# A change to a kernel

A Trainium2 kernel in raw Bass for eight cores. Each change is traced through the code before it is run; then its result is given, and at the end why.

## The inputs

From the reference program:

~~~python
kernel_name = 'mk_seq_preln_d1_jaxref_1024_2306a2'
def setup_inputs(seed: int = 0):
    np.random.seed(seed)
    _w = jnp.asarray
    def _L0_attn_setup():
        import jax, jax.numpy as jnp
        import numpy as np
        B, T, D, H = (1, 4096, 1024, 16)
        DK = D // H
        SCALE = 1.0 / float(np.sqrt(DK))
        NEG = -1000000000.0
        key = jax.random.key(seed)
        k1, k2, k3 = jax.random.split(key, 3)
        x = jax.random.normal(k1, (B, T, D), dtype=jnp.float32)
        Wqkv = jax.random.normal(k2, (3 * D, D), dtype=jnp.float32) * 0.02
        Wout = jax.random.normal(k3, (D, D), dtype=jnp.float32) * 0.02
        return {'x': x, 'Wqkv': Wqkv, 'Wout': Wout}
    _L0_attn_in = _L0_attn_setup()
    def _L0_ffn_setup():
        import jax, jax.numpy as jnp
        import numpy as np
        B, S, D = (4, 1024, 1024)
        NH, DH = (16, 64)
        FF = 4096
        NE = 8
        OUT = 1024
        def _scaled(k, shape, scale=0.02):
            return jax.random.normal(k, shape, jnp.float32) * scale
        def _layer_norm(x, g, b):
            m = x.mean(-1, keepdims=True)
            v = x.var(-1, keepdims=True)
            return (x - m) * jax.lax.rsqrt(v + 1e-05) * g + b
        def _rel_shift(x):
            b, h, q, k = x.shape
            x = jnp.pad(x, ((0, 0), (0, 0), (0, 0), (1, 0)))
            return x.reshape(b, h, k + 1, q)[:, :, 1:, :].reshape(b, h, q, k)
        ks = jax.random.split(jax.random.key(seed), 12)
        return {'x': jax.random.normal(ks[0], (B, S, D), jnp.float32), 'Wqkv': _scaled(ks[1], (D, 3 * D)), 'Wo': _scaled(ks[2], (D, D)), 'Wr': _scaled(ks[3], (D, D)), 'u_bias': _scaled(ks[4], (NH, DH)), 'v_bias': _scaled(ks[5], (NH, DH)), 'ln1_g': jnp.ones((D,), jnp.float32), 'ln1_b': jnp.zeros((D,), jnp.float32), 'Wff1': _scaled(ks[6], (D, FF)), 'bff1': jnp.zeros((FF,), jnp.float32), 'Wff2': _scaled(ks[7], (FF, D)), 'bff2': jnp.zeros((D,), jnp.float32), 'ln2_g': jnp.ones((D,), jnp.float32), 'ln2_b': jnp.zeros((D,), jnp.float32), 'Wg': _scaled(ks[8], (D, NE)), 'We1': _scaled(ks[9], (NE, D, FF)), 'be1': jnp.zeros((NE, FF), jnp.float32), 'We2': _scaled(ks[10], (NE, FF, D)), 'be2': jnp.zeros((NE, D), jnp.float32), 'ln3_g': jnp.ones((D,), jnp.float32), 'ln3_b': jnp.zeros((D,), jnp.float32), 'Wout': _scaled(ks[11], (D, OUT))}
    _L0_ffn_in = _L0_ffn_setup()
    _d = {
        "L0_attn_x": _L0_attn_in["x"],
        "L0_attn_Wqkv": _L0_attn_in["Wqkv"],
        "L0_attn_Wout": _L0_attn_in["Wout"],
        "L0_ffn_Wqkv": _L0_ffn_in["Wqkv"],
        "L0_ffn_Wo": _L0_ffn_in["Wo"],
        "L0_ffn_Wr": _L0_ffn_in["Wr"],
        "L0_ffn_u_bias": _L0_ffn_in["u_bias"],
        "L0_ffn_v_bias": _L0_ffn_in["v_bias"],
        "L0_ffn_ln1_g": _L0_ffn_in["ln1_g"],
        "L0_ffn_ln1_b": _L0_ffn_in["ln1_b"],
        "L0_ffn_Wff1": _L0_ffn_in["Wff1"],
        "L0_ffn_bff1": _L0_ffn_in["bff1"],
        "L0_ffn_Wff2": _L0_ffn_in["Wff2"],
        "L0_ffn_bff2": _L0_ffn_in["bff2"],
        "L0_ffn_ln2_g": _L0_ffn_in["ln2_g"],
        "L0_ffn_ln2_b": _L0_ffn_in["ln2_b"],
        "L0_ffn_Wg": _L0_ffn_in["Wg"],
        "L0_ffn_We1": _L0_ffn_in["We1"],
        "L0_ffn_be1": _L0_ffn_in["be1"],
        "L0_ffn_We2": _L0_ffn_in["We2"],
        "L0_ffn_be2": _L0_ffn_in["be2"],
        "L0_ffn_ln3_g": _L0_ffn_in["ln3_g"],
        "L0_ffn_ln3_b": _L0_ffn_in["ln3_b"],
        "L0_ffn_Wout": _L0_ffn_in["Wout"],
    }
    _x0 = _d["L0_attn_x"]
    _d["L0_attn_x"] = jax.random.normal(jax.random.fold_in(jax.random.key(seed), 1), (8, 2048, 1024), dtype=_x0.dtype)
    del _x0
    return _d
~~~

## The kernel

This version passes the check below. Parts that the changes do not touch are left out, as marked.

~~~python
import numpy as np
import ml_dtypes
import concourse.bass as bass
import concourse.mybir as mybir
from concourse.bass_utils import run_bass_kernel_spmd
F32 = mybir.dt.float32
BF16 = mybir.dt.bfloat16
U8 = mybir.dt.uint8
I32 = mybir.dt.int32
AF = mybir.ActivationFunctionType
ALU = mybir.AluOpType
AX = mybir.AxisListType
# ... lines 13 to 15 left out
NE = 8
EPS = 1e-5
SCALE = 0.125
NB = 15
EMIN = float(np.exp(np.float32(-10.0)))
EMAX = float(np.exp(np.float32(10.0)))
KB = 1024
BASE = 16512
def host_consts(T):
# ... lines 25 to 27 left out
    pe = np.concatenate([np.sin(sinu), np.cos(sinu)], axis=1).astype(np.float32)
    peT = np.ascontiguousarray(pe.T).astype(ml_dtypes.bfloat16)
    ident = np.eye(128, dtype=ml_dtypes.bfloat16)
    tri = np.tril(np.ones((128, 128), dtype=np.uint8), k=-1)
    down8 = np.broadcast_to(8.0 - np.arange(8, dtype=np.float32), (128, 8)).copy()
# ... lines 33 to 39 stand in the diff
    rc = np.broadcast_to(np.concatenate(f).astype(np.float32), (128, 688))
    rc = np.concatenate([rc, np.arange(128, dtype=np.float32)[:, None]], axis=1)
    um = np.concatenate([np.triu(np.ones((128, 128)), k=1), np.ones((128, 128))], axis=1)
    return np.ascontiguousarray(rc), um.astype(ml_dtypes.bfloat16)
# ... lines 44 to 49 left out
class Ctx:
    def __init__(self, T):
        self.T, self.TT, self.TC, self.NTC = T, T // 128, T // 512, T // 256
        nc = self.nc = bass.Bass("TRN2", target_bir_lowering=False)
        self.pe, self.ve, self.sc, self.gp, self.sy = (
            nc.tensor, nc.vector, nc.scalar, nc.gpsimd, nc.sync)
# ... lines 56 to 77 left out
        for nm in ("g1", "b1", "g2", "b2", "g3", "b3"):
# ... lines 79 to 84 left out
        s["bd"] = [nc.dram_tensor(f"bd{h}", [T * T], BF16, kind="Internal").ap()
                   for h in range(NH)]
        for nm, shape, dt in [("x2", [T, D], F32), ("lnx2", [T, D], F32),
                              ("h1", [T, D], F32), ("h2", [T, D], F32),
# ... lines 89 to 102 stand in the diff
            ("ident", [128, 128], BF16),
            ("tri", [128, 128], U8), ("down8", [128, 8], F32),
            ("uv", [128, 16], F32), ("wg", [128, NE * 8], BF16),
# ... lines 106 to 111 stand in the diff
            ("nmra", [128, 1], F32), ("rstda", [128, 1], F32),
            ("bn12b", [128, 12], F32), ("mvb", [128, 2], F32),
# ... lines 114 to 120 left out
    def psv(self, bank, off, *dims):
        return bass.AP(self.PS, bank * 512 + off, [[4096, 128]] + [list(d) for d in dims])
    def here(self, name, shape, dt):
        t = self.nc.alloc_sbuf_tensor_at(name, shape, dt, offset=self.top)
        n = int(np.prod(shape[1:])) * {F32: 4, I32: 4, BF16: 2, U8: 1}[dt]
        self.top += (n + 31) // 32 * 32
        assert self.top <= 229368, (name, self.top)
# ... lines 128 to 137 stand in the diff
        self.b, self.k = b, {"plain": 4, "gained": 5, "copied": 6}[kind]
        if before:
            self.v, self.v0 = before.v, before.v0 + before.k * b.TT
            self.s, self.s0 = before.s, before.s0 + b.TT
# ... lines 142 to 145 left out
    def done(self, i):
# ... lines 147 to 156 left out
        c, ve, v, sx = self.b.c, self.b.ve, self.v, "ab"[i % 2]
# ... lines 158 to 162 left out
    def scale(self, i, src=None, out=None, g=None, bias=None):
        c, ve, v, sx = self.b.c, self.b.ve, self.v, "ab"[i % 2]
# ... lines 165 to 175 left out
    def cast(self, i, out_bf, src):
        self.b.ve.wait_ge(self.v, self.f32(i))
        self.b.ve.tensor_copy(out_bf, src).then_inc(self.v, 1)
def transposes(pe, psb, src, ident):
    for c in range(8):
        last = pe.matmul(psb[:, c * 128:(c + 1) * 128], src[:, c * 128:(c + 1) * 128],
# ... lines 182 to 190 left out
        b.top = b.arena
# ... lines 192 to 197 left out
        for nm in ("ident", "tri", "down8", "uv", "bff1c"):
# ... lines 199 to 207 left out
    def pool(self):
        b = self.b
        b.gp.dma_start(out=b.c["wg"][:, :],
                       in_=bass.AP(b.i["fWg"].tensor, 0, [[8, 128], [1024, 8], [1, 8]])
                       ).then_inc(self.wg, 16)
# ... lines 213 to 217 left out
class Qkv:
    UNITS = 24
    def __init__(self, b, name, off, before=None):
        self.b = b
        b.top = off
# ... lines 223 to 233 left out
    def pool_weights(self, src, pace=None):
# ... lines 235 to 242 left out
    def pe_unit(self, tc, k):
        b, pe = self.b, self.b.pe
        U = self.u0 + tc * self.UNITS + k
# ... lines 246 to 250 left out
        for dc in range(8):
# ... lines 252 to 254 left out
            else:
                tt, half = 4 * tc + (k - 16) // 2, k % 2
# ... lines 257 to 259 left out
            mm = pe.matmul(b.ps[U % 4], w, x, start=(dc == 0), stop=(dc == 7))
        mm.then_inc(self.mm, 1)
    def place(self, tc, k):
# ... lines 263 to 265 left out
        tt, half = 4 * tc + (k - 16) // 2, k % 2
        return blocks(self.VA, tt * 1040 + half * 8 * 65, [65, 8], [1, 64])
    def act_unit(self, tc, k):
        U = self.u0 + tc * self.UNITS + k
# ... lines 270 to 272 left out
    def dve_unit(self, tc, k):
        U = self.u0 + tc * self.UNITS + k
# ... lines 275 to 279 left out
    def over(self, eng):
        n = self.u0 + self.b.TC * self.UNITS
        eng.wait_ge(self.mm, n)
        eng.wait_ge(self.on_act, n // 2)
        eng.wait_ge(self.on_dve, n // 2)
        eng.wait_ge(self.ones, 2 if self.u0 else 1)
# ... lines 286 to 290 left out
        self.W = b.here("aWqkvT", [128, 8 * 3 * D], BF16)
# ... lines 292 to 297 left out
    def pool(self):
        self.pool_weights(self.b.i["aWqkvT"], lambda j: self.x_landed(self.b.gp, j + 1))
# ... lines 300 to 303 left out
        for tt in range(b.TT):
# ... lines 305 to 310 left out
        for tt in range(4):
# ... lines 312 to 327 left out
        for tt in range(4):
# ... lines 329 to 349 left out
        for tt in range(1, 4):
# ... lines 351 to 365 left out
        ve = self.b.ve
# ... lines 367 to 379 left out
        self.W = b.here("fqkv", [128, 8 * 3 * D], BF16)
    def pool(self):
        self.prev.prev.over(self.b.gp)
        self.pool_weights(self.b.i["fWqkv"])
# ... lines 384 to 399 left out
class Attention:
    CHUNKS, RING = 8, 3
    def __init__(self, b, name, prev, q, off, before=None, bd=None):
        self.b, self.prev, self.bd = b, prev, bd
        self.QT, self.KT, self.VA = q.QT, q.KT, q.VA
        b.top = off
        self.P = [b.here(f"{name}P{s}", [128, b.TT * 1024], BF16) for s in range(2)]
# ... lines 407 to 453 left out
    def bank_free(self, eng, use):
# ... lines 455 to 457 left out
        kind, i = self.uses[r - 2]
# ... lines 459 to 464 left out
    def fill_total(self, f):
        F = self.fills()
        return sum(16 * (2 if F[i][1] < F[i][0] // 8 else 8) for i in range(f % self.RING, f + 1,
                                                                         self.RING))
    def sp(self):
        if not self.bd:
            return
        b, T = self.b, self.b.T
        self.bd.over(b.sy)
        F = self.fills()
        for f, (g, kc) in enumerate(F):
            tcc, hp = divmod(g, 8)
            if f >= self.RING:
                g0, kc0 = F[f - self.RING]
                b.sy.wait_ge(self.s_mm, 2 * (self.m0 + self.step_of[g0, 4 * kc0 + 3]) + 2)
            for h in range(2):
                src, dst = b.s["bd"][2 * hp + h].tensor, self.sh[f % self.RING][h]
# ... lines 482 to 506 left out
    def pe_scores(self, g, sc):
        b, T, pe = self.b, self.b.T, self.b.pe
# ... lines 509 to 515 left out
        for h in range(2):
# ... lines 517 to 521 left out
            mm = pe.matmul(b.ps[2 * (m % 3) + h][:, c0:512],
# ... lines 523 to 526 left out
        if self.bd:
# ... lines 528 to 530 left out
            for h in range(2):
                for j in range(c0 // 128, 4):
                    at = j * 512 + (sc % 4) * 128
                    mm = pe.matmul(b.ps[2 * (m % 3) + h][:, j * 128:(j + 1) * 128],
# ... lines 535 to 541 left out
        tt, head = 4 * tcc + j, 2 * hp + h
# ... lines 543 to 545 left out
        last = self.step_of[g, tt]
# ... lines 547 to 585 left out
        for half in range(2):
# ... lines 587 to 596 left out
        b, T = self.b, self.b.T
# ... lines 598 to 605 left out
    def dve_probabilities(self, m, g, sc):
        b, ve, P = self.b, self.b.ve, self.P[g % 2]
# ... lines 608 to 622 left out
        b, ve = self.b, self.b.ve
# ... lines 624 to 642 left out
    def over(self, eng):
        eng.wait_ge(self.t_ev, self.t0 + self.b.TT)
class Project:
    def __init__(self, b, name, prev, ctxT, res, gains, off, before=None):
        self.b, self.name, self.prev, self.ctxT = b, name, prev, ctxT
        self.res, self.gains, self.n0 = res, gains, b.TT if before else 0
        b.top = off
# ... lines 650 to 660 left out
        self.w_ld = b.sem("o_w_ld")
# ... lines 662 to 666 left out
        b.gp.dma_start(out=blocks(self.W, 0, [D, 8], [1, D]),
                       in_=bass.AP(src.tensor, 0, [[D, 128], [128 * D, 8], [1, D]])
                       ).then_inc(self.w_ld, 16)
# ... lines 670 to 683 left out
        for it in range(b.TT + 2):
# ... lines 685 to 693 left out
    def pe_project(self, tt):
# ... lines 695 to 697 left out
        for half in range(2):
            for dc in range(8):
                mm = pe.matmul(b.ps[(n % 2) * 2 + half],
# ... lines 701 to 705 left out
        b, ve = self.b, self.b.ve
        self.prev.over(ve)
        for it in range(b.TT + 2):
# ... lines 709 to 725 left out
        b.top = w_at
        self.W = b.here("o1W", [128, 8 * D], BF16)
        b.top = lnx2_at
# ... lines 729 to 731 left out
    def pool(self):
        self.prev.prev.over(self.b.gp)
        self.pool_weights(self.b.i["aWoutT"])
# ... lines 735 to 737 left out
        for tt in range(3):
            self.sp_load(tt)
        for tt in range(b.TT):
# ... lines 741 to 750 left out
        for tt in range(b.TT):
# ... lines 752 to 776 left out
    def over(self, eng):
        TT = self.b.TT
        eng.wait_ge(self.t_ev, TT)
        for j in range(3):
            eng.wait_ge(self.sm_st[j], 16 * len(range(j, TT, 3)))
        for j in range(2):
            eng.wait_ge(self.lf_st[j], 16 * len(range(j, TT, 2)))
# ... lines 784 to 789 left out
        b.top = w_at
        self.W = b.here("o2W", [128, 8 * D], BF16)
# ... lines 792 to 794 left out
    def pool(self):
        self.prev.over(self.b.gp)
        self.pool_weights(self.b.i["fWo"])
# ... lines 798 to 802 left out
        for tt in range(3):
            self.sp_load(tt)
        for tt in range(b.TT):
# ... lines 806 to 811 left out
        for tt in range(b.TT - 2, b.TT):
# ... lines 813 to 823 left out
        for tt in range(b.TT):
# ... lines 825 to 836 left out
        ve, n = self.b.ve, self.n0 + tt
# ... lines 838 to 848 left out
    def over(self, eng):
        TT = self.b.TT
        eng.wait_ge(self.t_ev, self.n0 + TT)
        for j in range(3):
            eng.wait_ge(self.hT_st[j], 16 * len(range(j, TT, 3)))
        for j in range(2):
            eng.wait_ge(self.lf_st[j], 16 * len(range(j, self.n0 + TT, 2)))
class Relative:
    RING = 3
    def __init__(self, b, prev, consts, w_at, off):
        self.b, self.prev, self.consts = b, prev, consts
        b.top = w_at
        self.Wr = b.here("Wr", [128, 8 * D], BF16)
        pe0 = b.here("s_pe0", [128, 8 * 512], BF16)
        b.top = off
# ... lines 864 to 866 left out
        after = b.top
        b.top = at
        self.qv = [b.here(f"qv{j}", [128, b.T], BF16) for j in range(2)]
        b.top = after
        self.bst = [[b.here(f"bst{h}{j}", [128, b.T], BF16) for j in range(self.RING)]
                    for h in range(2)]
        self.w_ld = b.sem("rl_w_ld")
# ... lines 874 to 888 left out
    def pool(self):
        b = self.b
        self.prev.prev.over(b.gp)
        b.gp.dma_start(out=blocks(self.Wr, 0, [D, 8], [1, D]),
                       in_=bass.AP(b.i["fWr"].tensor, 0, [[D, 128], [128 * D, 8], [1, D]])
                       ).then_inc(self.w_ld, 16)
# ... lines 895 to 917 left out
    def pe(self):
        b, T, TC, pe = self.b, self.b.T, self.b.TC, self.b.pe
        self.prev.over(pe)
        pe.wait_ge(self.w_ld, 16)
        for i in range(8 * TC):
# ... lines 923 to 927 left out
            for dc in range(8):
                mm = pe.matmul(b.ps[i % 4],
# ... lines 930 to 935 left out
        for n, (u, p) in enumerate(self.pairs):
# ... lines 937 to 943 left out
            for lo in range(c0 // 512 * 512, c1, 512):
                a = max(c0, lo)
                for h in range(2):
                    r0, bank = 64 * h, 4 * h + 2 * (n % 2) + (lo - c0 // 512 * 512) // 512
                    mm = pe.matmul(b.ps[bank][:, a - lo:512],
# ... lines 949 to 958 left out
    def act(self):
# ... lines 960 to 966 left out
        for n, (u, p) in enumerate(self.pairs):
# ... lines 968 to 970 left out
            dst, src = self.scores(n, 0)
            b.sc.activation(dst, src, AF.Copy).then_inc(self.b_act, 1)
    def dve(self):
        b, ve = self.b, self.b.ve
# ... lines 975 to 982 left out
        for n, (u, p) in enumerate(self.pairs):
# ... lines 984 to 987 left out
            if p == 0 and u >= self.RING:
                ve.wait_ge(self.b_st[1][u % self.RING], 16 * (u // self.RING))
            dst, src = self.scores(n, 1)
            ve.tensor_copy(dst, src).then_inc(self.b_dve, 1)
    def dve_queries(self, hp):
# ... lines 993 to 995 left out
        b.ve.tensor_scalar(self.qv[hp % 2][:, :], self.prev.QT[:, hp * b.T: (hp + 1) * b.T],
                           b.c["uv"][:, 8 + hp: 9 + hp], None, ALU.add, ALU.bypass
                           ).then_inc(self.qv_ok, 1)
    def over(self, eng):
        for h in range(2):
# ... lines 1001 to 1029 stand in the diff
    def __init__(self, b, prev, consts, off):
        self.b, self.prev, self.consts = b, prev, consts
        b.top = off
        self.hid_at = b.top
        self.hid = b.here("hidT", [128, 32 * 256], BF16)
        self.hw = [b.here(f"hw{j}", [128, 8 * 256], BF16) for j in range(2)]
        self.moe_at = b.top
        b.top += 15 * KB
        self.ring_at = b.top
        self.ring = [b.here(f"W{j}", [128, 8192], BF16) for j in range(self.RING)]
        self.sel = b.here("sel", [NE, 16 * 128], BF16)
        self.be2 = b.here("be2b", [NE, D], BF16)
        b.top = self.moe_at + 15 * KB + 16 * KB
# ... lines 1043 to 1048 left out
        self.rc = b.here("rcs", [128, 689], F32)
        self.um = b.here("ums", [128, 256], BF16)
        assert b.top <= self.moe_at + 15 * KB + 48 * KB
        self.w_ld = [b.sem(f"f_w_ld{j}") for j in range(self.RING)]
# ... lines 1053 to 1055 left out
        self.up_mm, self.relu, self.dn_mm, self.dn_ev = (
            b.sem("f_up_mm"), b.sem("f_relu"), b.sem("f_dn_mm"), b.sem("f_dn_ev"))
# ... lines 1058 to 1061 left out
        self.gv, self.gexp, self.gate_st = b.sem("f_gate"), b.sem("f_gexp"), b.sem("f_gate_st")
        self.be_ld = b.sem("f_be_ld")
        self.ln = Ln(b, "copied", prev.ln)
    def slot(self, L):
        return (L + 3) % self.RING
# ... lines 1067 to 1073 stand in the diff
        b.gp.dma_start(out=self.weights(L)[:, :],
                       in_=bass.AP(src, (L % 4) * 128 * 8192, [[8192, 128], [1, 8192]])
                       ).then_inc(self.w_ld[self.slot(L)], 16)
    def pool_first(self):
        for L in range(6):
            self.b.gp.wait_ge(self.prev.p_ev, self.prev.n0 + 1 + 2 * L)
            self.load(L)
    def pool(self):
        b = self.b
        self.prev.over(b.gp)
        for L in range(6, 8):
            self.load(L)
        b.gp.dma_start(out=self.be2[:, :], in_=b.i["be2"]).then_inc(self.be_ld, 16)
    def sp(self):
# ... lines 1088 to 1091 left out
        for t, nm in ((self.g, "g2"), (self.bias, "b2"), (self.bf2, "bff2r")):
            b.sy.dma_start(out=t[:, :], in_=b.i[nm]).then_inc(self.g_ld, 16)
# ... lines 1094 to 1109 left out
        b.sy.dma_start(out=bass.AP(b.s["gates"].tensor, 0, [[b.TT, 128], [1, b.TT]]),
                       in_=b.c["gate"][:, :]).then_inc(self.gate_st, 16)
# ... lines 1112 to 1121 left out
        for t2 in range(2):
# ... lines 1123 to 1133 left out
        for fc in sorted(self.PIECES):
# ... lines 1135 to 1138 left out
        for fc in range(32):
# ... lines 1140 to 1147 left out
    def up(self, fc, W, hw):
        for dc in range(8):
            at = dc * 1024 + (fc % 8) * 128
            mm = self.b.pe.matmul(self.b.ps[fc % 2][:, 0:256], W[:, at: at + 128],
                                  hw[:, dc * 256: dc * 256 + 256],
                                  start=(dc == 0), stop=(dc == 7))
        return mm
    def down(self, fc, i, W, first=0):
        t2, dh = divmod(i, 2)
        at = (fc % 8) * 1024 + dh * 512
        return self.b.pe.matmul(
            self.b.ps[4 + i][:, :], self.hid[:, fc * 256 + t2 * 128: fc * 256 + t2 * 128 + 128],
            W[:, at: at + 512], start=(fc == first), stop=(fc == 31))
    def pe_down(self, u):
        pe = self.b.pe
        pe.wait_ge(self.relu, u * 32 + 32)
        for i in range(4):
            if u:
                pe.wait_ge(self.dn_ev, (u - 1) * 4 + i + 1)
            for fc in range(32):
                if u == 0 and i == 0 and fc % 8 == 0:
                    self.loaded(pe, 4 + fc // 8)
                mm = self.down(fc, i, self.weights(4 + fc // 8))
            mm.then_inc(self.dn_mm, 1)
    def pe_piece(self, u, fc):
        b, pe = self.b, self.b.pe
        kind, t2 = self.PIECES[fc]
# ... lines 1175 to 1180 left out
        else:
# ... lines 1182 to 1184 left out
            for dc in range(8):
                mm = pe.matmul(b.ps[3][:, 0:8], self.ht[t2][:, dc * 128:(dc + 1) * 128],
# ... lines 1187 to 1214 left out
        b, ve = self.b, self.b.ve
# ... lines 1216 to 1227 left out
        b, ve = self.b, self.b.ve
        u, t2 = divmod(ti, 2)
# ... lines 1230 to 1241 left out
        ve = self.b.ve
        u, t2 = divmod(ti, 2)
# ... lines 1244 to 1252 left out
        ve = self.b.ve
# ... lines 1254 to 1258 left out
        b, ve, v, c = self.b, self.b.ve, self.gv, self.b.c
# ... lines 1260 to 1265 left out
        ve.reduce_max(gm, lg, axis=AX.X).then_inc(v, 1)
# ... lines 1267 to 1273 left out
        ve.reduce_max(gm, ge, axis=AX.X).then_inc(v, 1)
# ... lines 1275 to 1277 left out
    def over(self, eng):
        NTC = self.b.NTC
        eng.wait_ge(self.gv, 7 * self.b.TT)
        eng.wait_ge(self.dn_mm, 4 * NTC)
        eng.wait_ge(self.relu, 32 * NTC)
        for j in range(2):
            eng.wait_ge(self.h2_st[j], 16 * NTC)
            eng.wait_ge(self.hb_st[j], 16 * NTC)
class Route:
    THR8, TRI8, THR16, JC, I128, I32, TI, P = 0, 64, 128, 384, 512, 640, 672, 688
    def __init__(self, b, dense):
        self.b, self.dense = b, dense
        b.top = dense.hid_at
# ... lines 1291 to 1294 left out
        self.t128 = [b.here(f"rt128{j}", [128, 128], F32) for j in range(3)]
# ... lines 1296 to 1304 stand in the diff
        b, pe, oh, um = self.b, self.b.pe, self.b.c["oh"], self.dense.um
        self.dense.over(pe)
        pe.wait_ge(self.dense.rc_ld, 32)
        for ti in range(16):
            mm = pe.matmul(b.ps[1][:, 0:8], um[:, 128:256], oh[:, ti * 8: ti * 8 + 8],
                           start=(ti == 0), stop=(ti == 15))
        mm.then_inc(self.mm, 1)
        pe.matmul(b.ps[0][:, 0:128], um[:, 0:128], oh[:, 0:128], start=True, stop=False)
        for s in range(1, 16):
            mm = pe.matmul(b.ps[0][:, s * 8:128], um[:, 128:256], oh[:, 0:128 - s * 8],
                           start=False, stop=(s == 15))
        mm.then_inc(self.mm, 1)
        pe.wait_ge(self.v, 37)
        for ti in range(16):
            mm = pe.matmul(b.ps[2][:, 0:64], self.Q[:, ti * 128: ti * 128 + 128],
                           self.K[:, ti * 64: ti * 64 + 64], start=(ti == 0), stop=(ti == 15))
        mm.then_inc(self.mm, 1)
    def dve(self):
        b, ve, v, c, rc = self.b, self.b.ve, self.v, self.b.c, self.dense.rc
# ... lines 1324 to 1350 left out
        ve.tensor_scalar(c["idxw"][:, :], self.ix[:, :], rc[:, self.P:self.P + 1], None, ALU.add,
                         ALU.bypass).then_inc(v, 1)
# ... lines 1353 to 1373 left out
        ve.scalar_tensor_tensor(self.q[:, :], self.kr[:, :], -128.0, self.rsel[:, :], ALU.mult,
                                ALU.add).then_inc(v, 1)
        ve.wait_ge(v, 17)
        ve.scalar_tensor_tensor(c["slot"][:, :], self.k[:, :], 128.0, self.q[:, :], ALU.mult,
                                ALU.add).then_inc(v, 1)
        ve.tensor_tensor(view(self.koh, 0, [32, 16], [1, 32]), view(self.k, 0, [1, 16], [0, 32]),
                         view(rc, self.I32, [0, 16], [1, 32]), ALU.is_equal).then_inc(v, 1)
        ve.wait_ge(v, 19)
        ve.tensor_scalar(view(self.K, 0, [64, 16], [1, 32]), view(self.koh, 0, [32, 16], [1, 32]),
                         rc[:, self.P:self.P + 1], None, ALU.mult, ALU.bypass).then_inc(v, 1)
        ve.tensor_tensor(view(self.K, 32, [64, 16], [1, 32]),
                         view(self.koh, 0, [32, 16], [1, 32]),
                         view(rc, self.TI, [1, 16], [0, 32]), ALU.mult).then_inc(v, 1)
        for ti in range(16):
            ve.tensor_scalar(self.Q[:, ti * 128: ti * 128 + 128], rc[:, self.I128:self.I128 + 128],
                             self.q[:, ti: ti + 1], None, ALU.is_equal, ALU.bypass).then_inc(v, 1)
        ve.wait_ge(self.mm, 3)
        ve.tensor_copy(self.t64[0][:, :], b.ps[2][:, 0:64]).then_inc(v, 1)
        ve.wait_ge(v, 38)
        ve.scalar_tensor_tensor(c["inv"][:, :], self.t64[0][:, 32:64], 128.0,
# ... lines 1394 to 1402 stand in the diff
                         ).then_inc(v, 1)
# ... lines 1404 to 1410 stand in the diff
        b.top = dense.moe_at
# ... lines 1412 to 1439 stand in the diff
        for t2 in range(2):
# ... lines 1441 to 1469 stand in the diff
            self.pe_up(j)
            if j + 1 < NB:
# ... lines 1472 to 1476 left out
        for t2 in range(2):
# ... lines 1478 to 1481 left out
    def pe_up(self, j):
        d, pe = self.d, self.b.pe
# ... lines 1484 to 1494 stand in the diff
        pe.wait_ge(d.dn_ev, 4 * u)
        if j == 0:
            pe.wait_ge(d.be_ld, 16)
        for i in range(4):
# ... lines 1499 to 1510 stand in the diff
        b, d, sc = self.b, self.d, self.b.sc
        self.route.over(sc)
        for j in range(NB):
            u = b.NTC + j
            sc.wait_ge(self.be_ld[j % 2], 16 * (j // 2 + 1))
            for fc in range(32):
                sc.wait_ge(d.up_mm, u * 32 + fc + 1)
                if fc == 0:
                    sc.wait_ge(d.dn_mm, u * 4)
# ... lines 1520 to 1527 left out
    def dve_transposed(self, j):
        b, d, ve = self.b, self.d, self.b.ve
        for t2 in range(2):
            ve.wait_ge(d.t_mm, b.TT + 2 * j + t2 + 1)
            if j >= 2:
                ve.wait_ge(d.up_mm, (b.NTC + j - 2) * 32 + 32)
            ve.tensor_copy(blocks(d.hw[j % 2], t2 * 128, [256, 8], [1, 128]),
                           b.psb[2 + t2][:, 0:1024]).then_inc(d.t_ev, 1)
# ... lines 1536 to 1542 stand in the diff
            n = 2 * j + t2
# ... lines 1544 to 1550 stand in the diff
        for j in range(NB):
            u = b.NTC + j
            for t2 in range(2):
                n = 2 * j + t2
                b.sy.wait_ge(d.dn_ev, 4 * u + 2 * t2 + 2)
                b.sy.dma_start(out=rows(b.s["ys"], n * 128, D), in_=self.yb[n % 3][:, :]
                               ).then_inc(self.y_st[n % 3], 16)
    def over(self, eng):
        u = self.b.NTC + NB
        eng.wait_ge(self.d.dn_mm, 4 * u)
        eng.wait_ge(self.d.dn_ev, 4 * u)
# ... lines 1562 to 1572 stand in the diff
        self.hr = [b.here(f"h2r{j}", [128, D], F32) for j in range(3)]
        self.hb = [b.here(f"h3b{j}", [128, D], BF16) for j in range(3)]
        self.ht = [b.here(f"h3ts{j}", [128, D], BF16) for j in range(3)]
        self.xr = [b.here(f"x2r{j}", [128, D], F32) for j in range(3)]
        self.ot = [b.here(f"ou{j}", [128, D], F32) for j in range(3)]
# ... lines 1578 to 1580 left out
        self.w_ld, self.g_ld = b.sem("w_w_ld"), b.sem("w_g_ld")
# ... lines 1582 to 1585 left out
        self.t_mm, self.t_ev = b.sem("w_t_mm"), b.sem("w_t_ev")
        self.o_mm, self.o_ev = b.sem("w_o_mm"), b.sem("w_o_ev")
# ... lines 1588 to 1594 stand in the diff
        b.gp.dma_start(out=self.g[:, :], in_=b.i["g3"]).then_inc(self.g_ld, 16)
        b.gp.dma_start(out=self.bias[:, :], in_=b.i["b3"]).then_inc(self.g_ld, 16)
        self.prev.over(b.gp)
        for tt in range(b.TT):
            if tt >= 3:
                b.gp.wait_ge(self.added, tt - 2)
            b.gather(self.yg[tt % 3][:, :], b.s["ys"], b.c["slot"][:, tt:tt + 1], NB * 256
                     ).then_inc(self.yg_ld[tt % 3], 16)
    def sp(self):
        b = self.b
        self.prev.over(b.sy)
        for tt in range(3):
            self.sp_load(tt)
        for tt in range(b.TT):
            if tt + 3 < b.TT:
                self.sp_load(tt + 3)
            b.sy.wait_ge(self.o_ev, tt + 1)
# ... lines 1612 to 1615 left out
    def sp_load(self, tt):
# ... lines 1617 to 1621 left out
        if tt >= 3:
            b.sy.wait_ge(self.o_ev, tt - 2)
        b.sy.dma_start(out=self.xr[tt % 3][:, :], in_=rows(b.s["x2"], tt * 128, D)
                       ).then_inc(self.xr_ld[tt % 3], 16)
    def pe(self):
        b, pe = self.b, self.b.pe
        self.prev.over(pe)
        pe.wait_ge(self.w_ld, 16)
        for it in range(b.TT + 1):
# ... lines 1631 to 1636 left out
            if it:
                self.pe_project(it - 1)
# ... lines 1639 to 1649 stand in the diff
        mm.then_inc(self.o_mm, 1)
    def act(self):
        b, sc = self.b, self.b.sc
        self.prev.over(sc)
        for it in range(b.TT + 1):
# ... lines 1655 to 1668 left out
                              ).then_inc(self.hb_ok, 1)
    def dve(self):
# ... lines 1671 to 1677 stand in the diff
                ve.wait_ge(self.yg_ld[it % 3], 16 * (it // 3 + 1))
                ve.tensor_tensor(hr[:, :], hr[:, :], self.yg[it % 3][:, :], ALU.add
# ... lines 1680 to 1687 stand in the diff
                self.ln.scale(it, hr, self.lf[it % 2][:, :], self.g[:, :], self.bias[:, :])
    def dve_out(self, tt):
        b, ve = self.b, self.b.ve
        ve.wait_ge(self.xr_ld[tt % 3], 16 * (tt // 3 + 1))
# ... lines 1692 to 1698 stand in the diff
                 "final"):
        st[name].pe()
def act_program(st):
    for name in ("qkv1", "att1", "out1", "qkv2", "rel", "att2", "out2", "dense", "moe", "final"):
# ... lines 1703 to 1707 left out
def pool_program(st):
    gp, cast = st["cast"].b.gp, st["cast"]
# ... lines 1710 to 1712 left out
    cast.pool(10, 1)
    st["out1"].pool()
    cast.pool(34, 2)
    st["qkv2"].pool()
# ... lines 1717 to 1723 stand in the diff
    cast.pool(cast.rest(), 1)
    st["moe"].pool()
# ... lines 1726 to 1757 left out
    if T not in _CACHE:
        _CACHE[T] = build_program(T)
    return _CACHE[T]
def make_inputs(full, T):
    peT, ident, tri, down8 = host_consts(T)
    rc, um = route_consts()
# ... lines 1764 to 1775 left out
    shared = dict(
# ... lines 1777 to 1780 left out
        fWe1=ups(full["L0_ffn_We1"]), fWe2=downs(full["L0_ffn_We2"]), fWout=full["L0_ffn_Wout"],
# ... lines 1782 to 1798 left out
    B, T, _ = x.shape
# ... lines 1800 to 1804 left out
~~~

## The check

Each version is built for the chip and then run in the instruction-level simulator with its race detector on. The run must end, and the outputs must be finite and agree with the reference within bounds. A version can fail by a data race, a semaphore race, a deadlock, NaN or inf, wrong values, a read of memory that it has not written, or a refusal by the build. The simulator fills memory that was never written with NaN and refuses most reads of bytes that still belong to an earlier tile.

## Change 1, to the kernel above

~~~diff
--- before.py
+++ after.py
@@ -33,7 +33,7 @@
     return peT, ident, tri, down8
 def route_consts():
     e8, a16 = np.arange(8), np.arange(16)
-    f = [np.tile(256.0 * e8, 8),
+    f = [np.tile(np.where(e8 == 0, -1.0, 256.0 * e8), 8),
          (e8[None, :] <= e8[:, None]).reshape(-1),
          np.tile(np.where(a16 == 0, 1e9, 128.0 * a16), 16),
          np.repeat(a16, 8), np.arange(128), np.arange(32), a16]
@@ -89,14 +89,15 @@
                               ("h1T", [D, T], BF16), ("h2b", [T, D], BF16),
                               ("ys", [NB * 256, D], BF16), ("gates", [T, 1], F32)]:
             s[nm] = nc.dram_tensor(nm, shape, dt, kind="Internal").ap()
-        s["we"] = [[nc.dram_tensor(f"we{w}{g}", [NE * 128, 8192], BF16, kind="Internal").ap()
+        s["we"] = [[nc.dram_tensor(f"we{w}{g}", [NE * 128 - 128, 8192], BF16,
+                                    kind="Internal").ap()
                     for g in range(4)] for w in range(2)]
         self.out = nc.dram_tensor("out", [T, D], F32, kind="ExternalOutput").ap()
         self.PS = nc.alloc_psum_tensor("ps", [128, 4096], F32)
         self.ps = [self.PS[:, j * 512:(j + 1) * 512] for j in range(8)]
         psb = self.PS.ap().bitcast(BF16)
         self.psb = [psb[:, j * 1024:(j + 1) * 1024] for j in range(8)]
-        self.last = {n: self.gp.to_reg(n - 1) for n in (NE * 128, T, NB * 256)}
+        self.last = {n: self.gp.to_reg(n - 1) for n in (NE * 128 - 128, NE * 128, NE * 512, T, NB * 256)}
         self.top = BASE
         c = self.c = {}
         for nm, shape, dt in [
@@ -106,6 +107,7 @@
             ("bff1c", [128, 32], F32), ("oh", [128, self.TT * 8], BF16),
             ("gate", [128, self.TT], F32), ("slot", [128, self.TT], I32),
             ("idxw", [128, 16], I32), ("inv", [128, 32], I32), ("expert", [128, 16], F32), ("ginv", [128, 32], I32),
+            ("idxs", [128, 16], I32), ("idx4", [128, 16], I32),
             ("zero", [128, 128], BF16),
             ("bn12a", [128, 12], F32), ("mva", [128, 2], F32),
             ("sda", [128, 1], F32), ("sdb", [128, 1], F32), ("epsc", [128, 1], F32),
@@ -128,10 +130,10 @@
         return t
     def sem(self, name):
         return self.nc.alloc_semaphore(name)
-    def gather(self, out, src, index, n):
+    def gather(self, out, src, index, n, offset=0):
         return self.gp.indirect_dma_start(
             out=out, out_offset=None, in_=src,
-            in_offset=bass.IndirectOffsetOnAxis(ap=index, axis=0),
+            in_offset=bass.IndirectOffsetOnAxis(ap=index, axis=0), element_offset=offset,
             bounds_check=self.last[n], oob_is_err=False)
 class Ln:
     def __init__(self, b, kind, before=None):
@@ -1001,29 +1003,33 @@
             for j in range(self.RING):
                 eng.wait_ge(self.b_st[h][j], 16 * len(range(j, self.units, self.RING)))
 class ExpertCast:
+    DIRECT = (3, 7)
     def __init__(self, b):
         self.b, self.n = b, 0
         self.done = [b.sem(f"cast{j}") for j in range(2)]
-        self.jobs = [(w, g, e, r) for e in range(NE) for w in range(2) for g in range(4)
+        self.jobs = [(g, e, r) for e in range(1, NE) for g in range(8) if g not in self.DIRECT
                      for r in range(2)]
     def pool(self, count, depth):
         b = self.b
         for n in range(self.n, self.n + count):
-            w, g, e, r = self.jobs[n]
+            g, e, r = self.jobs[n]
             if n >= depth:
                 b.gp.wait_ge(self.done[(n - depth) % 2], 16 * ((n - depth) // 2 + 1))
-            src = b.i["fWe1" if w == 0 else "fWe2"].tensor
+            src = b.i["fWe1" if g < 4 else "fWe2"].tensor
             b.gp.dma_start(
-                out=bass.AP(b.s["we"][w][g].tensor, (e * 128 + r * 64) * 8192,
-                            [[2048, 256], [1, 2048]]),
-                in_=bass.AP(src, ((g * NE + e) * 128 + r * 64) * 8192, [[2048, 256], [1, 2048]])
+                out=bass.AP(b.s["we"][g // 4][g % 4].tensor,
+                            ((e - 1) * 128 + r * 64) * 8192, [[2048, 256], [1, 2048]]),
+                in_=bass.AP(src, (((g % 4) * NE + e) * 128 + r * 64) * 8192,
+                            [[2048, 256], [1, 2048]])
             ).then_inc(self.done[n % 2], 16)
         self.n += count
     def rest(self):
         return len(self.jobs) - self.n
-    def over(self, eng):
-        for j in range(2):
-            eng.wait_ge(self.done[j], 16 * len(self.jobs) // 2)
+    def known(self, eng, e):
+        n = len([j for j in self.jobs if j[1] <= e])
+        for k in range(2):
+            if n > k:
+                eng.wait_ge(self.done[k], 16 * len(range(k, n, 2)))
 class Dense:
     RING = 10
     PIECES = {2: ("T", 0), 6: ("G", 0), 14: ("T", 1), 19: ("G", 1)}
@@ -1067,7 +1073,7 @@
     def weights(self, L):
         return self.ring[self.slot(L)]
     def loaded(self, eng, L):
-        eng.wait_ge(self.w_ld[self.slot(L)], 16 * (L // self.RING + 1))
+        eng.wait_ge(self.w_ld[self.slot(L)], 16)
     def load(self, L):
         b = self.b
         src = b.i["fWff1" if L < 4 else "fWff2"].tensor
@@ -1296,9 +1302,9 @@
         self.t64 = [b.here(f"rt64{j}", [128, 64], F32) for j in range(2)]
         self.nb, self.ends, self.base = (
             b.here(f"rt_{nm}", [128, 8], F32) for nm in ("nb", "ends", "base"))
-        self.E, self.ix, self.rsel, self.bsel, self.kr, self.k, self.q = (
+        self.E, self.ix, self.rsel, self.bsel, self.kr, self.k, self.q, self.same, self.ixp = (
             b.here(f"rt_{nm}", [128, 16], F32)
-            for nm in ("E", "ix", "rsel", "bsel", "kr", "k", "q"))
+            for nm in ("E", "ix", "rsel", "bsel", "kr", "k", "q", "same", "ixp"))
         assert b.top <= dense.hid_at + 16 * KB
         self.mm, self.v = b.sem("rt_mm"), b.sem("rt_v")
     def pe(self):
@@ -1394,9 +1400,21 @@
                                 self.t64[0][:, 0:32], ALU.mult, ALU.add).then_inc(v, 1)
         ve.scalar_tensor_tensor(c["ginv"][:, :], self.t64[0][:, 0:32], 16.0,
                                 self.t64[0][:, 32:64], ALU.mult, ALU.add).then_inc(v, 1)
+        ve.tensor_tensor(self.same[:, 1:16], self.ix[:, 1:16], self.ix[:, 0:15], ALU.is_equal
+                         ).then_inc(v, 1)
+        ve.tensor_scalar(self.ixp[:, :], self.ix[:, :], rc[:, self.P:self.P + 1], None, ALU.add,
+                         ALU.bypass).then_inc(v, 1)
+        ve.wait_ge(v, 42)
+        ve.scalar_tensor_tensor(self.ixp[:, 1:16], self.same[:, 1:16], 1024.0,
+                                self.ixp[:, 1:16], ALU.mult, ALU.add).then_inc(v, 1)
+        ve.wait_ge(v, 43)
+        ve.tensor_scalar(c["idxs"][:, :], self.ixp[:, :], 128.0, None, ALU.subtract, ALU.bypass
+                         ).then_inc(v, 1)
+        ve.tensor_scalar(c["idx4"][:, :], self.ixp[:, :], 4.0, None, ALU.mult, ALU.bypass
+                         ).then_inc(v, 1)
         ve.tensor_scalar(c["expert"][:, :], self.E[:, :], 7.0, None, ALU.min, ALU.bypass
                          ).then_inc(v, 1)
-        ve.wait_ge(v, 41)
+        ve.wait_ge(v, 46)
         ve.tensor_scalar(view(self.dense.sel, 0, [128, 16], [1, 128]),
                          bass.AP(c["expert"], 0, [[16, NE], [1, 16], [0, 128]]),
                          rc[0:NE, self.P:self.P + 1], None, ALU.is_equal, ALU.bypass
@@ -1404,7 +1422,7 @@
     def experts_known(self, eng):
         eng.wait_ge(self.v, 9)
     def over(self, eng):
-        eng.wait_ge(self.v, 42)
+        eng.wait_ge(self.v, 47)
 class Moe:
     def __init__(self, b, dense, route, cast):
         self.b, self.d, self.route, self.cast = b, dense, route, cast
@@ -1412,28 +1430,32 @@
         self.tok = [[b.here(f"tok{j}{t}", [128, D], BF16) for t in range(2)] for j in range(2)]
         self.yb = [b.here(f"yb{j}", [128, D], BF16) for j in range(3)]
         self.be = [b.here(f"be{j}", [128, 32], F32) for j in range(2)]
+        self.gs = b.here("gs", [128, 32], F32)
         assert b.top <= dense.moe_at + 15 * KB
         self.tok_ld = [b.sem(f"m_tok_ld{j}") for j in range(2)]
         self.be_ld = [b.sem(f"m_be_ld{j}") for j in range(2)]
         self.y_st = [b.sem(f"m_y_st{j}") for j in range(3)]
-        self.gs = [b.here(f"gs{j}", [128, 2], F32) for j in range(2)]
-        assert b.top <= dense.moe_at + 15 * KB
-        self.gs_ld = [b.sem(f"m_gs_ld{j}") for j in range(2)]
+        self.gs_ld = b.sem("m_gs_ld")
     def pool(self):
-        b, gp = self.b, self.b.gp
-        self.d.over(gp)
-        gp.wait_ge(self.d.gate_st, 16)
-        self.cast.over(gp)
+        b, gp, d = self.b, self.b.gp, self.d
+        for g in range(4):
+            gp.wait_ge(d.up_mm, (b.NTC - 1) * 32 + 8 * g + 8)
+            self.pool_first(g)
+        d.over(gp)
+        gp.wait_ge(d.gate_st, 16)
         self.route.experts_known(gp)
         self.pool_bias(0)
         self.route.over(gp)
         self.pool_tokens(0)
-        for j in range(NB):
+        for g in range(4, 8):
+            self.pool_first(g)
+        for j in range(1, NB):
+            self.pool_tokens(j)
+            self.pool_bias(j)
+            if j < NE:
+                self.cast.known(gp, j)
             for g in range(8):
                 self.pool_weights(j, g)
-                if g == 3 and j + 1 < NB:
-                    self.pool_tokens(j + 1)
-                    self.pool_bias(j + 1)
     def pool_tokens(self, j):
         if j >= 2:
             self.b.gp.wait_ge(self.d.t_mm, self.b.TT + 2 * (j - 2) + 2)
@@ -1441,29 +1463,39 @@
             k = 2 * j + t2
             self.b.gather(self.tok[j % 2][t2][:, :], self.b.s["h2b"],
                           self.b.c["inv"][:, k:k + 1], self.b.T).then_inc(self.tok_ld[j % 2], 16)
-        if j >= 2:
-            self.b.gp.wait_ge(self.d.dn_ev, 4 * (self.b.NTC + j - 2) + 4)
-        for t2 in range(2):
-            k = 2 * j + t2
-            self.b.gather(self.gs[j % 2][:, t2:t2 + 1], self.b.s["gates"],
-                          self.b.c["ginv"][:, k:k + 1], self.b.T).then_inc(self.gs_ld[j % 2], 16)
+            self.b.gather(self.gs[:, k:k + 1], self.b.s["gates"], self.b.c["ginv"][:, k:k + 1],
+                          self.b.T).then_inc(self.gs_ld, 16)
     def pool_bias(self, j):
         if j >= 2:
             self.b.gp.wait_ge(self.d.relu, (self.b.NTC + j - 2) * 32 + 32)
         self.b.gather(self.be[j % 2][:, :], self.b.i["be1r"], self.b.c["idxw"][:, j:j + 1],
                       NE * 128).then_inc(self.be_ld[j % 2], 16)
+    def pool_first(self, g):
+        b, d = self.b, self.d
+        src = b.i["fWe1" if g < 4 else "fWe2"].tensor
+        b.gp.dma_start(out=d.weights(g)[:, :],
+                       in_=bass.AP(src, (g % 4) * NE * 128 * 8192, [[8192, 128], [1, 8192]])
+                       ).then_inc(d.w_ld[d.slot(g)], 16)
     def pool_weights(self, j, g):
-        d, gp = self.d, self.b.gp
-        L = 8 + 8 * j + g
-        if L >= 8 + d.RING:
-            before, g0 = divmod(L - d.RING - 8, 8)
-            u0 = self.b.NTC + before
-            if g0 < 4:
-                gp.wait_ge(d.up_mm, u0 * 32 + 8 * g0 + 8)
-            else:
-                gp.wait_ge(d.dn_mm, u0 * 4 + g0 - 4 + 1)
-        self.b.gather(d.weights(L)[:, :], self.b.s["we"][g // 4][g % 4],
-                      self.b.c["idxw"][:, j:j + 1], NE * 128).then_inc(d.w_ld[d.slot(L)], 16)
+        b, d, gp = self.b, self.d, self.b.gp
+        u = b.NTC + j - 1
+        if g < 4:
+            gp.wait_ge(d.up_mm, u * 32 + 8 * g + 8)
+        else:
+            gp.wait_ge(d.dn_mm, u * 4 + g - 4 + 1)
+        if g not in self.cast.DIRECT:
+            b.gather(d.weights(g)[:, :], b.s["we"][g // 4][g % 4], b.c["idxs"][:, j:j + 1],
+                     NE * 128 - 128).then_inc(d.w_ld[d.slot(g)], 16)
+            return
+        src = b.i["fWe1" if g < 4 else "fWe2"].tensor
+        for k in range(4):
+            b.gather(d.weights(g)[:, k * 2048:(k + 1) * 2048],
+                     bass.AP(src, 0, [[2048, 4 * NE * 512], [1, 2048]]), b.c["idx4"][:, j:j + 1],
+                     NE * 512, (g % 4) * NE * 128 * 8192 + k * 2048
+                     ).then_inc(d.w_ld[d.slot(g)], 16)
+    def loaded(self, eng, j, g):
+        n = 64 if g in self.cast.DIRECT else 16
+        eng.wait_ge(self.d.w_ld[self.d.slot(g)], 32 + n * j)
     def pe(self):
         self.pe_transposes(0)
         for j in range(NB):
@@ -1484,11 +1516,10 @@
         u = self.b.NTC + j
         pe.wait_ge(d.t_ev, self.b.TT + 2 * j + 2)
         for fc in range(32):
-            L = 8 + 8 * j + fc // 8
             if fc % 8 == 0:
-                d.loaded(pe, L)
+                self.loaded(pe, j, fc // 8)
             pe.wait_ge(d.relu, u * 32 + fc - 1)
-            d.up(fc, d.weights(L), d.hw[j % 2]).then_inc(d.up_mm, 1)
+            d.up(fc, d.weights(fc // 8), d.hw[j % 2]).then_inc(d.up_mm, 1)
     def pe_down(self, j):
         d, pe = self.d, self.b.pe
         u = self.b.NTC + j
@@ -1499,12 +1530,11 @@
             pe.matmul(self.b.ps[4 + i], d.sel[:, j * 128: j * 128 + 128],
                       d.be2[:, (i % 2) * 512: (i % 2) * 512 + 512], start=True, stop=False)
         for fc in range(32):
-            L = 8 + 8 * j + 4 + fc // 8
             if fc % 8 == 0:
-                d.loaded(pe, L)
+                self.loaded(pe, j, 4 + fc // 8)
                 pe.wait_ge(d.relu, u * 32 + fc + 8)
             for i in range(4):
-                mm = d.down(fc, i, d.weights(L), None)
+                mm = d.down(fc, i, d.weights(4 + fc // 8), None)
             if fc % 8 == 7:
                 mm.then_inc(d.dn_mm, 1)
     def act(self):
@@ -1536,7 +1566,7 @@
     def dve_out(self, j):
         b, d, ve = self.b, self.d, self.b.ve
         u = b.NTC + j
-        ve.wait_ge(self.gs_ld[j % 2], 32 * (j // 2 + 1))
+        ve.wait_ge(self.gs_ld, 32 * (j + 1))
         ve.wait_ge(d.dn_mm, 4 * u + 4)
         for i in range(4):
             t2, dh = divmod(i, 2)
@@ -1544,7 +1574,7 @@
             if n >= 3:
                 ve.wait_ge(self.y_st[n % 3], 16 * (n // 3))
             ve.tensor_scalar(self.yb[n % 3][:, dh * 512: dh * 512 + 512], b.ps[4 + i],
-                             self.gs[j % 2][:, t2:t2 + 1], None, ALU.mult, ALU.bypass
+                             self.gs[:, n:n + 1], None, ALU.mult, ALU.bypass
                              ).then_inc(d.dn_ev, 1)
     def sp(self):
         b, d = self.b, self.d
@@ -1562,11 +1592,11 @@
         for j in range(3):
             eng.wait_ge(self.y_st[j], 16 * len(range(j, 2 * NB, 3)))
 class Output:
+    BANKS = (0, 2, 6)
     def __init__(self, b, prev, dense):
         self.b, self.prev, self.d = b, prev, dense
-        free = [dense.weights(8 + 8 * NB - 10 + j) for j in range(2)]
-        self.W = free[0]
-        b.top = dense.ring_at + 16 * KB * dense.slot(8 + 8 * NB - 9)
+        self.W = dense.ring[1]
+        b.top = dense.ring_at + 16 * KB * 2
         self.g = b.here("g3s", [128, D], F32)
         self.bias = b.here("b3s", [128, D], F32)
         b.top = dense.ring_at + 16 * KB * 3
@@ -1588,7 +1618,6 @@
         self.ln = Ln(b, "gained", dense.ln)
     def pool(self):
         b = self.b
-        b.gp.wait_ge(self.d.dn_mm, 4 * (b.NTC + NB - 1))
         b.gp.dma_start(out=blocks(self.W, 0, [D, 8], [1, D]),
                        in_=bass.AP(b.i["fWout"].tensor, 0, [[D, 128], [128 * D, 8], [1, D]])
                        ).then_inc(self.w_ld, 16)
@@ -1639,11 +1668,11 @@
     def pe_project(self, tt):
         b, pe = self.b, self.b.pe
         pe.wait_ge(self.t_ev, tt + 1)
-        if tt >= 2:
-            pe.wait_ge(self.o_ev, tt - 1)
+        if tt >= 3:
+            pe.wait_ge(self.o_ev, tt - 2)
         for half in range(2):
             for dc in range(8):
-                mm = pe.matmul(b.ps[(tt % 2) * 2 + half],
+                mm = pe.matmul(b.ps[self.BANKS[tt % 3] + half],
                                self.ht[tt % 3][:, dc * 128:(dc + 1) * 128],
                                self.W[:, dc * D + half * 512: dc * D + half * 512 + 512],
                                start=(dc == 0), stop=(dc == 7))
@@ -1671,7 +1700,7 @@
         b, ve = self.b, self.b.ve
         self.prev.over(ve)
         ve.wait_ge(self.g_ld, 32)
-        for it in range(b.TT + 2):
+        for it in range(b.TT + 3):
             if it < b.TT:
                 hr = self.hr[it % 3]
                 ve.wait_ge(self.hr_ld[it % 3], 16 * (it // 3 + 1))
@@ -1680,8 +1709,8 @@
                                  ).then_inc(self.added, 1)
                 ve.wait_ge(self.added, it + 1)
                 self.ln.stats(it, hr)
-            if it >= 2:
-                self.dve_out(it - 2)
+            if it >= 3:
+                self.dve_out(it - 3)
             if it < b.TT:
                 if it >= 2:
                     ve.wait_ge(self.hb_ok, it - 1)
@@ -1692,7 +1721,7 @@
         if tt >= 3:
             ve.wait_ge(self.o_st[tt % 3], 16 * (tt // 3))
         ve.wait_ge(self.o_mm, tt + 1)
-        ve.tensor_tensor(self.ot[tt % 3][:, :], b.psv((tt % 2) * 2, 0, [1, 1024]),
+        ve.tensor_tensor(self.ot[tt % 3][:, :], b.psv(self.BANKS[tt % 3], 0, [1, 1024]),
                          self.xr[tt % 3][:, :], ALU.add).then_inc(self.o_ev, 1)
 def pe_program(st):
     for name in ("qkv1", "att1", "out1", "qkv2", "rel", "att2", "out2", "dense", "route", "moe",
@@ -1717,7 +1746,6 @@
     st["rel"].pool()
     cast.pool(14, 2)
     st["rel"].over(gp)
-    cast.pool(28, 1)
     st["out2"].pool()
     st["dense"].pool_first()
     st["dense"].pool()
~~~

### Trace

1. The diff, hunk by hunk.
 - `route_consts`: the first THR8 threshold of each group of eight goes from 0 to -1.
 - `Ctx`: the `we` tensors lose 128 rows. `last` gains registers for 896 and 4096. Constants `idxs` and `idx4` are added. `gather` passes `element_offset`.
 - `ExpertCast`: 84 jobs instead of 128 (experts 1..7, g not in (3, 7)). `known` replaces `over`.
 - `Dense.loaded`: always waits for 16.
 - `Route`: `same`, `ixp`, five more DVE ops, `v` ends at 47.
 - `Moe`: one `gs` of 32 columns with one semaphore `gs_ld`. Fixed weight slots, `pool_first`, a reordered `pool`, skipped gathers for a repeated expert, new `w_ld` totals.
 - `Output`: `W = dense.ring[1]`, banks (0, 2, 6), one wait removed, `dve_out` delayed by one trip.
 - `pool_program`: `cast.pool(28, 1)` removed.

2. Block counts. Does -1 break NB = 15? The tile is eight values repeated eight times, so the inner index is the block number. If it is compared with each expert's count, every expert gets at least one block. With k non-empty experts the total is at most floor((2048-k)/256) + k + (8-k), which is 15 for every k from 1 to 8. Block 0 is then expert 0, and block j has expert at most j. The comparison line is left out, but this is the only reading under which `pool_first` and `known` make sense.

3. Route counts. The copy to `t64[0]` makes `v` 38, `inv` 39, `ginv` 40, `same` 41, `ixp` 42. The wait for 42 covers the in-place update (43). The wait for 43 covers `idxs` (44) and `idx4` (45). `expert` is 46, awaited before `sel` (47). `over` waits 47, so the numbers agree. Two-tensor inputs all start at partition 0, so no quadrants differ. Column 0 of `same` is never read.

4. Index bounds. For a new expert e, `idxs` is (e-1)*128+p, at most 895, and the bound register holds 895. For a repeated expert it is at least 1024-128 = 896, so it is skipped. For E = 8 it is also 896 or more. `idx4` is at most 4*1023 = 4092 against 4095, and 4096 or more when repeated. Column 0 of `idxs` is negative at expert 0, but `for j in range(1, NB)` never uses it.

5. Direct gather address. The source rows are 2048 elements. The offset (g%4)*NE*128*8192 + k*2048 plus idx4*2048 gives ((g%4)*NE*128 + e*128 + p)*8192 + k*2048, which is what the cast read. If the input is wider than BF16, the Trainium skill's page on DMA allows a cast during DMA from GpSimd, direct and indirect.

6. Cast counts. The printed calls issue 10 + 34 + 14 = 58, then `rest` 26. Job n waits for job n-2 or n-1, so each `done` semaphore has one job in flight. `known(gp, j)` waits 16*6*j on each. Jobs are sorted by expert, so it covers experts up to j. The `done` waits at j = 1 do not cover job 83, but it writes rows 832 to 895, and block 1 reads only rows 0 to 127. The addresses are disjoint. A detector that ignored the index values could object; nothing printed settles that.

7. Weight slots. `slot(g)` is 3..9, 0. `pool_first(0)` waits `up_mm` at (NTC-1)*32+8, the last dense use of that slot as far as is printed. Slots 4..7 follow `d.over` and `dn_mm`. `w_ld` reaches 16 (dense), 32 (first), then +16 or +64 per j, matching `32 + n * j`. At j = 1 the gather waits for unit 0's matmuls, which had waited for 32. The four direct gathers share a semaphore, but the wait is for all four. At j = 14 g = 3 needs 32+896 = 928, the full count.

8. Progress. PE order is up(0), transposes(1), down(0), up(1). Pool issues tokens(1) before weights(1, 0), so transposes(1) is not blocked. Tokens(2) follows weights(1, 7), which needs down(0) only. No cycle shows here.

9. Gate scales. The new lines are `self.b.gather(self.gs[:, k:k + 1], ...).then_inc(self.gs_ld, 16)` and, on DVE, `ve.wait_ge(self.gs_ld, 32 * (j + 1))`. Columns are unique, so dropping the `dn_ev` wait creates no overwrite. Does it also drop the order of the increments? Pool at j = 0: `pool_tokens(0)` issues gs columns 0 and 1, total 32. Then come four `pool_first` DMAs with no wait. Then `pool_tokens(1)`, where `if j >= 2` skips the wait, issues columns 2 and 3, total 64. Nothing between them waits on `gs_ld` or on anything that follows from it.

10. Taken alone, DVE's wait for 32 in `dve_out(0)` can therefore be met by, say, 28 increments of columns 0 and 1 plus 4 of columns 2 and 3. The Trainium skill's DMA page warns of exactly this: two DMAs in flight on one semaphore let a threshold pass before the earlier one has landed, and one queue does not order completions. DVE then scales with `self.gs[:, n:n + 1]` partly unwritten.

11. Does a later wait close it? At j = 2, `pool_tokens(2)` waits `t_mm` for block 0, which depends on `tok_ld`, not `gs_ld`. By then weights(1, 7) had waited `dn_mm` of unit 0, while `dve_out(0)` itself waits for that same `dn_mm`. So Pool may issue tokens(2) before DVE's first `gs_ld` wait passes. The removed form used `gs_ld[j % 2]` with a `dn_ev` wait before reuse, which ordered each threshold. No such line is left.

12. Other Moe semaphores. `tok_ld[j % 2]` is reissued only after `t_mm` of j-2, `be_ld[j % 2]` only after `relu` of j-2. Both stay ordered.

13. Space. Moe: 8192 + 6144 + 256 + 128 = 14720 of 15360 bytes. Route grows by 128 bytes, constants by 128; the full totals cannot be formed from the printed lines.

14. Output. `ring[1]` and slot 2 are not MoE slots now; dense's `rcs` and `ums` there are finished by `route.over`, which Pool has passed. Bank 6 with `psv(6, 0, [1, 1024])` covers 6 and 7. Project(tt) waits `o_ev` of tt-2, which matches three sets. The transposes' banks are left out. DVE at it = 3 runs out(0), whose matmuls need only scale(0) and scale(1).

15. Weighing. The `gs_ld` wait is the one place where increments of different, unordered DMAs can meet a threshold, from the first block on. The resulting unordered read of `gs` is the same fault seen as data, but the semaphore is its cause and is expected to be reported first. The forecast is a semaphore race; the chance of passing rests on a detector that treats one queue's completions as ordered.

Verdict before the run: it fails with a semaphore race (chance of passing: 14 in 100).

### Result

The version passed the check. It also gave the right result on a Trainium2 chip.

## Why change 1 passed

A near version read memory that it had not written, or went out of bounds:

~~~text
IndexError: indirect indices [512, 516, 520, 524, 528, 532, 536, 540, 544, 548, 552, 556, 560, 564, 568, 572, 576, 580, 584, 588, 592, 596, 600, 604, 608, 612, 616, 620, 624, 628, 632, 636, 640, 644, 648, 652, 656, 660, 664, 668, 672, 676, 680, 684, 688, 692, 696, 700, 704, 708, 712, 716, 720, 724, 728, 732, 736, 740, 744, 748, 752, 756, 760, 764, 768, 772, 776, 780, 784, 788, 792, 796, 800, 804, 808, 812, 816, 820, 824, 828, 832, 836, 840, 844, 848, 852, 856, 860, 864, 868, 872, 876, 880, 884, 888, 892, 896, 900, 904, 908, 912, 916, 920, 924, 928, 932, 936, 940, 944, 948, 952, 956, 960, 964, 968, 972, 976, 980, 984, 988, 992, 996, 1000, 1004, 1008, 1012, 1016, 1020] address outside the 8388 [cut]
~~~

From that version to this one (the hunks that bear on the fault; 4 others are left out):

~~~diff
--- before.py
+++ after.py
@@ -1484,10 +1486,10 @@
         if g not in self.cast.DIRECT:
             b.gather(d.weights(g)[:, :], b.s["we"][g // 4][g % 4], b.c["idxs"][:, j:j + 1],
-                     NE * 128).then_inc(d.w_ld[d.slot(g)], 16)
+                     NE * 128 - 128).then_inc(d.w_ld[d.slot(g)], 16)
             return
         src = b.i["fWe1" if g < 4 else "fWe2"].tensor
         for k in range(4):
             b.gather(d.weights(g)[:, k * 2048:(k + 1) * 2048],
-                     bass.AP(src, 0, [[2048, NE * 512], [1, 2048]]), b.c["idx4"][:, j:j + 1],
+                     bass.AP(src, 0, [[2048, 4 * NE * 512], [1, 2048]]), b.c["idx4"][:, j:j + 1],
                      NE * 512, (g % 4) * NE * 128 * 8192 + k * 2048
                      ).then_inc(d.w_ld[d.slot(g)], 16)
~~~

The place that could most easily have broken is the direct weight gather. For `DIRECT = (3, 7)`, `(g % 4) * NE * 128 * 8192` is 3 * 8388608 = 25165824 elements, and the index is added to that. The source must therefore span all four groups: `[[2048, 4 * NE * 512], [1, 2048]]` is 16384 rows, 33554432 elements. The largest address is 25165824 + 3 * 2048 + 4092 * 2048 + 2047 = 33554431, the last element.

The near version declared `[[2048, NE * 512], [1, 2048]]`, 8388608 elements. Its message lists 512 to 1020 in steps of 4, which is 4 * (128 + p), the `idx4` column of an expert 1 block. All are under the bound 4095, so none is skipped, yet 25165824 + 512 * 2048 lies outside "the 8388 [cut]", likely 8388608. Without the offset, row 1020 would end at element 2091007, well inside, so the offset must be counted. The rule follows from the message and the repair: index times row step plus offset must stay inside the declared source, whatever `bounds_check` lets through.

The other lines of change 1 that carry the row count agree with each other: cast row `e - 1`, `idxs` less 128, bound 895, and 896 rows.

The trace in hindsight. Steps 10, 11 and 15 are wrong. Step 9's account of Pool's issue order is true, and step 10's mix of increments holds only for the `gs_ld` wait taken alone; what is false is that a mix can meet it in `dve_out(0)` and that DVE then reads unwritten columns. Step 11 says "No such line is left", taking `gs_ld` alone as the order. Step 8 already gave PE's order: transposes(1) before down(0) (the lines that would show it, after `if j + 1 < NB:`, are left out). DVE runs `dve_transposed(1)` before `dve_out(0)`, and its wait on `d.t_mm` makes the `gs_ld` wait follow transposes(1), which likely waits for the full `tok_ld[1]` (the call order and that wait are left out). The second token gather of block 1 is issued after `gs` columns 0 and 1. The Trainium skill's DMA page says a semaphore increment lands only after every earlier write from its engine, across queues, and on SWDGE all 16 engines post one. So both columns have landed. The same holds for each later j, and at j = 14 the wait for 480 is the full total.

Step 7 writes "Slots 4..7" where it means the weights g = 4..7, which lie in slots 7, 8, 9 and 0; the weights g = 1..3 in slots 4 to 6 are loaded before `d.over`. Step 5 computed the gather address but never compared it with `4 * NE * 512`, the one extent whose near form failed.

To carry over. When a gather gains an element offset, add the offset, the largest admitted index times the row step, and the row length, and compare the sum with the declared source extent, not only with the index bound. Before calling a shared DMA semaphore racy, trace the consumer's earlier waits for a later full count posted by the same engines.
